# A change to a kernel

A Trainium2 kernel in raw Bass. Each change is traced through the code before it is run; then its result is given, and at the end why.

## The inputs

From the reference program:

~~~python
kernel_name = 'mk_adaln_d1_jaxref_r8_ed7e6e'
~~~

The reference program's inputs, by name, type and shape:

~~~text
L0_attn_x: float32 [16, 512, 128]
L0_attn_norm_g: float32 [128]
L0_attn_norm_b: float32 [128]
L0_attn_f_Win: float32 [512, 128]
L0_attn_f_convw: float32 [256, 1, 4]
L0_attn_f_convb: float32 [256]
L0_attn_f_Wx: float32 [40, 256]
L0_attn_f_Wdt: float32 [256, 8]
L0_attn_f_bdt: float32 [256]
L0_attn_f_Alog: float32 [256, 16]
L0_attn_f_D: float32 [256]
L0_attn_f_Wout: float32 [128, 256]
L0_attn_b_Win: float32 [512, 128]
L0_attn_b_convw: float32 [256, 1, 4]
L0_attn_b_convb: float32 [256]
L0_attn_b_Wx: float32 [40, 256]
L0_attn_b_Wdt: float32 [256, 8]
L0_attn_b_bdt: float32 [256]
L0_attn_b_Alog: float32 [256, 16]
L0_attn_b_D: float32 [256]
L0_attn_b_Wout: float32 [128, 256]
L0_ffn_gate_w: float32 [128, 8]
L0_ffn_ew1: float32 [8, 128, 256]
L0_ffn_ew2: float32 [8, 128, 256]
L0_ffn_ew3: float32 [8, 256, 128]
L0_ffn_sw1: float32 [128, 256]
L0_ffn_sw2: float32 [128, 256]
L0_ffn_sw3: float32 [256, 128]
L0_c: float32 [16, 128]
L0_wmod: float32 [128, 768]
~~~

## The kernel

This version passes the check below. Parts that the changes do not touch are left out, as marked.

~~~python
import concourse.bass as bass
from concourse import mybir
from contextlib import ExitStack
NB, T, D = 16, 512, 128
P = 128
NT = T // P
E = 2 * D
NH = E // P
N = 16
R = 8
TAPS = 4
NX = 8
NE = NX + 1
HID = 2 * D
EPS = 1e-5
STEPS = 2 * N
PAD = TAPS - 1
KINDS = 6
XN = 0
U, DTR, BCP, DT, Z, VT = 0, 2, 3, 4, 6, 8
PREP = 10
POSTF = 1 + 2 * PREP
PIECES = POSTF + NH
POSTB, PROJ, H2T, GATE, DOWN = 0, 2, 3, 4, 5
PREP_SLOT = (20, 4)
U_AT, DTR_AT, DT_AT, Z_AT, V_AT, VT_AT = 0, 3, 4, 6, 7, 8
LN_SLOT, XN_SLOT, RES_SLOT = 14, 19, 19
POST_F_SLOT = 17
POSTB_SLOT, PROJ_SLOT, FX_SLOT, LN3_SLOT, H2T_SLOT, GATE_SLOT = 1, 4, 5, 6, 8, 9
UP_SLOT, DOWN_SLOT = 9, 13
def piece(d, kind, half=0):
    return 1 + PREP * d + kind + half
def up_at(slot):
    k = slot - UP_SLOT
    return k if 0 <= k < 2 * NE else None
def down_at(slot):
    e, odd = divmod(slot - DOWN_SLOT, 2)
    return e if 0 <= e < NE and not odd else None
ORDER = [NX] + list(range(NX))
def adaln_mamba_moe(nc, t, out):
    f32, u32 = mybir.dt.float32, mybir.dt.uint32
    ALU, ACT = mybir.AluOpType, mybir.ActivationFunctionType
    ctx = ExitStack()
    with ctx:
        def sb(name, shape, dt=f32):
            return ctx.enter_context(nc.sbuf_tensor(name, shape, dt))
        def ps(name, shape):
            return ctx.enter_context(nc.psum_tensor(name, shape, f32))
        def sem(name):
            return ctx.enter_context(nc.semaphore(name))
        ident = sb("ident", [P, P])
# ... lines 52 to 59 left out
        wcT = [sb(f"wcT{d}", [D, NH, TAPS, P]) for d in range(2)]
        wzT = [sb(f"wzT{d}", [D, NH, P]) for d in range(2)]
        wxT = [sb(f"wxT{d}", [P, NH, R + 2 * N]) for d in range(2)]
        wdtT = [sb(f"wdtT{d}", [R, NH, P]) for d in range(2)]
# ... lines 64 to 88 left out
        th = sb("th", [P, 2, T])
        u = [sb(f"u{d}", [P, NH, T]) for d in range(2)]
        zs = [sb(f"zs{d}", [P, NH, T]) for d in range(2)]
        dtr = sb("dtr", [R, T])
        bc = [sb(f"bc{d}", [P, NT, 2 * N]) for d in range(2)]
        xb = sb("xb", [P, NH, T])
        ab = sb("ab", [P, NH, T])
        dt_ = [sb(f"dt{d}", [P, NH, T]) for d in range(2)]
        v = xb
        vT = [sb(f"vT{d}", [P, NT, E]) for d in range(2)]
        bt = sb("bt", [P, 2, NT, E])
        a = [sb(f"a{d}", [P, 2, NH, T]) for d in range(2)]
        h = sb("h", [P, 2, NH, T])
        acc = [sb(f"acc{d}", [P, NT, E]) for d in range(2)]
        def part(buf, rows, lo, shape):
            flat = buf.rearrange("p a b c -> p (a b c)") if len(buf.shape) == 4 else buf.rearrange("p a b -> p (a b)")
            size = 1
            for k in shape:
                size *= k
            flat = flat[0:rows, lo:lo + size]
            if len(shape) == 1:
                return flat
            if len(shape) == 2:
                return flat.rearrange("p (a b) -> p a b", b=shape[1])
            return flat.rearrange("p (a b c) -> p a b c", b=shape[1], c=shape[2])
        win_tap = [part(bt[:, :, :, :], P, d * NH * TAPS * D, [NH, TAPS, D]) for d in range(2)]
# ... lines 115 to 144 left out
        act = sb("act", [P, 2, 2, T])
        facc = sb("facc", [P, NT, D])
        osb = sb("osb", [P, NT, D])
        psB = ps("psB", [P, NH * T])
        psH = ps("psH", [P, NT * E])
        psP = ps("psP", [P, T])
        F0 = ps("F0", [P, T])
        F1 = ps("F1", [P, T])
        F2 = ps("F2", [P, T])
        mod_dram = nc.dram_tensor("mod_table", (NB, KINDS * D), f32, kind="Internal").ap()
        loaded = sem("loaded")
        const_ok = sem("const_ok")
        ident_ok = sem("ident_ok")
        taps_ok = sem("taps_ok")
        wt_tr = sem("wt_tr")
        wt_ev = sem("wt_ev")
# ... lines 161 to 173 left out
        pP_full = sem("pP_full")
        pP_free = sem("pP_free")
        th_s = sem("th_s")
        silu_s = sem("silu_s")
        sp_s = sem("sp_s")
        dt_s = sem("dt_s")
        v_s = sem("v_s")
        bt_s = sem("bt_s")
        pB_full = sem("pB_full")
        a_s = sem("a_s")
        h_s = sem("h_s")
        pH_full = sem("pH_full")
# ... lines 186 to 207 left out
        GATES = 13
        GATE_D = 6
        LOADS = 16 * 29
        MOD_STEPS = 12
        CONSTS = 8
        block = ctx.enter_context(nc.Block())
        def wait(eng, s, value):
            if not (isinstance(value, int) and value <= 0):
                eng.wait_ge(s, value)
        def passes(eng, body):
            body(0, True, False, False)
            body(1, True, True, False)
            with eng.Fori(2, NB - 1) as b:
                body(b, True, True, False)
            body(NB - 1, True, True, True)
            body(NB, False, True, True)
        @block.sync
        def _(sp):
# ... lines 226 to 257 left out
            def load(b):
                wait(sp, rN_s, 2 * b)
                sp.dma_start(x[:, :, :], t["x"][bass.ds(b, 1)].rearrange("a (k p) d -> p (a k) d", p=P))\
                    .then_inc(x_in, 16)
                row = mod_dram[bass.ds(b, 1), 0:3 * D].broadcast_to([P, 3 * D])
                sp.dma_start(modA[:, :, :].rearrange("p k d -> p (k d)"), row).then_inc(modA_in, 16)
            load(0)
            def body(b, scan, ffn, last):
                if ffn:
                    fb = b - 1
                    wait(sp, o_s, 2 * fb)
                    row = mod_dram[bass.ds(fb, 1), 2 * D:6 * D].broadcast_to([P, 4 * D])
                    sp.dma_start(modF[:, :, :].rearrange("p k d -> p (k d)"), row).then_inc(modF_in, 16)
                if scan and not last:
                    load(b + 1)
                if ffn:
                    sp.wait_ge(o_s, 2 * fb + 2)
                    sp.dma_start(out[bass.ds(fb, 1)].rearrange("a (k p) d -> p (a k) d", p=P), osb[:, :, :])\
                        .then_inc(out_d, 16)
            passes(sp, body)
            sp.wait_ge(out_d, 16 * NB)
        @block.gpsimd
        def _(pool):
# ... lines 281 to 285 left out
            g.iota(iota8[:, :], pattern=[[1, NX]], base=0, channel_multiplier=0,
                   allow_small_or_imprecise_dtypes=True).then_inc(const_ok, 1)
            g.memset(mhalf[:, :], -0.5).then_inc(const_ok, 1)
            def over_tiles(row):
                return row.unsqueeze(1).broadcast_to([P, NT, D])
            def bmul(step, d, n):
                wait(pool, pB_full, step - 1)
                if n == 0:
                    wait(pool, pP_free, PIECES * bmul.b + piece(d, VT, 1) + 1)
                g.tensor_tensor(bt[:, n % 2, :, :], vT[d][:, :, :],
                                bc[d][:, :, n:n + 1].broadcast_to([P, NT, E]), ALU.mult).then_inc(bt_s, 1)
            def rsqrt(dst, src):
                return g.tensor_tensor(dst, src, mhalf[:, :], ALU.pow)
            def norms(b, slot):
                if slot == LN_SLOT:
                    if isinstance(b, int) and b == 0:
                        pool.wait_ge(const_ok, CONSTS)
                    pool.wait_ge(lnA, 20 * b + 10)
                    rsqrt(rstd[:, :], stat[:, :, 3]).then_inc(rstdA, 1)
                if slot == LN_SLOT + 2:
                    pool.wait_ge(zA, 8 * b + 4)
                    pool.wait_ge(modA_in, 16 * b + 16)
                    wait(pool, pP_full, PIECES * (b - 1) + XN + 1)
                    g.tensor_tensor(xn[:, :, :], z1[:, :, :], over_tiles(modA[:, 1, :]), ALU.mult).then_inc(h1_s, 1)
                    pool.wait_ge(h1_s, 2 * b + 1)
                    g.tensor_tensor(z1[:, :, :], xn[:, :, :], over_tiles(modA[:, 0, :]), ALU.add).then_inc(h1_s, 1)
                if slot == LN_SLOT + 3:
                    pool.wait_ge(lnA, 20 * b + 20)
                    rsqrt(rstd[:, :], stat[:, :, 3]).then_inc(rstdA, 1)
                if slot == RES_SLOT:
                    wait(pool, rC_s, b)
                    g.tensor_tensor(rN[:, :, :], z1[:, :, :], over_tiles(modA[:, 2, :]), ALU.mult).then_inc(rN_s, 1)
                    pool.wait_ge(rN_s, 2 * b + 1)
                    pool.wait_ge(x_in, 16 * b + 16)
                    g.tensor_tensor(rN[:, :, :], rN[:, :, :], x[:, :, :], ALU.add).then_inc(rN_s, 1)
            def make_v(b, d):
                pool.wait_ge(dt_s, 2 * b + d + 1)
                wait(pool, pP_full, PIECES * (b - 1) + piece(1, VT, 1) + 1 if d == 0
                     else PIECES * b + piece(0, VT, 1) + 1)
                g.tensor_tensor(v[:, :, :], u[d][:, :, :], dt_[d][:, :, :], ALU.mult).then_inc(v_s, 1)
            def gate_y(b, d, half):
                if d == 0:
                    pool.wait_ge(pP_free, PIECES * b + POSTF + half + 1)
                    wait(pool, F2_full, (DOWN + NE) * (b - 1) + PROJ + 1)
                else:
                    pool.wait_ge(F2_free, (DOWN + 1) * b + POSTB + half + 1)
                g.tensor_tensor(yg[d][:, half, :], yt[d][:, :], zs[d][:, half, :], ALU.mult).then_inc(yg_s[d], 1)
            def ffn_side(fb, slot):
                if slot - POSTB_SLOT in (1, 2):
                    gate_y(fb, 1, slot - POSTB_SLOT - 1)
                if slot == FX_SLOT:
                    pool.wait_ge(F2_free, (DOWN + 1) * fb + PROJ + 1)
                    pool.wait_ge(rC_s, fb + 1)
                    wait(pool, o_s, 2 * fb)
                    g.tensor_tensor(x2[:, :, :], fx[:, :, :], rC[:, :, :], ALU.add).then_inc(x2_s, 1)
                if slot == LN3_SLOT:
                    pool.wait_ge(lnF, 10 * fb + 10)
                    rsqrt(rstdF[:, :], statF[:, :, 3]).then_inc(rstdF_s, 1)
                if slot == LN3_SLOT + 1:
                    pool.wait_ge(zF_s, NT * fb + NT)
                    g.tensor_tensor(fx[:, :, :], zF[:, :, :], over_tiles(modF[:, 2, :]), ALU.mult).then_inc(h2_s, 1)
                    pool.wait_ge(h2_s, 2 * fb + 1)
                    g.tensor_tensor(zF[:, :, :], fx[:, :, :], over_tiles(modF[:, 1, :]), ALU.add).then_inc(h2_s, 1)
                k = up_at(slot - 2)
                if k is not None:
                    at = 2 * NE * fb + k
                    pool.wait_ge(pf_s, at + 1)
                    pool.wait_ge(F1_free, at + 1)
                    wait(pool, F2_full, (DOWN + NE) * fb + DOWN + k // 2 - 1 if k >= 4 else (DOWN + NE) * fb)
                    g.tensor_tensor(act[:, k // 2 % 2, k % 2, :], pf[:, k % 2, :], gf[:, k % 3, :], ALU.mult)\
                        .then_inc(act_s, 1)
                if slot == STEPS - 1:
                    pool.wait_ge(facc_s, NX * NT * fb + NX * NT)
                    g.tensor_tensor(fx[:, :, :], facc[:, :, :], over_tiles(modF[:, 3, :]), ALU.mult).then_inc(o_s, 1)
                    pool.wait_ge(o_s, 2 * fb + 1)
                    wait(pool, out_d, 16 * fb)
                    g.tensor_tensor(osb[:, :, :], fx[:, :, :], x2[:, :, :], ALU.add).then_inc(o_s, 1)
            def side(b, slot, prep_b, prep_f, post_f):
                if post_f and slot - POST_F_SLOT in (1, 2):
                    gate_y(b, 0, slot - POST_F_SLOT - 1)
                if prep_f is not None:
                    norms(prep_f, slot)
                    if slot == PREP_SLOT[0] + V_AT:
                        make_v(prep_f, 0)
                if prep_b and slot == PREP_SLOT[1] + V_AT:
                    make_v(b, 1)
            for slot in range(STEPS):
                side(-1, slot, False, 0, False)
            bmul.b = 0
            bmul(0, 0, 0)
            def body(b, scan, ffn, last):
                for slot in range(STEPS):
                    if scan:
                        nxt = slot + 1
                        if nxt < STEPS:
                            bmul.b = b
                            bmul(STEPS * b + nxt, nxt // N, nxt % N)
                        elif not last:
                            bmul.b = b + 1
                            bmul(STEPS * b + nxt, 0, 0)
                    if scan:
                        side(b, slot, True, None if last else b + 1, True)
                    if ffn:
                        ffn_side(b - 1, slot)
            passes(pool, body)
        @block.scalar
        def _(act_e):
# ... lines 393 to 398 left out
            for d in range(2):
                s.activation(aneg[d][:, :, :], aneg[d][:, :, :], ACT.Copy, scale=-1.0).then_inc(halved, 1)
                s.activation(convb[d][:, :], convb[d][:, :], ACT.Copy, scale=0.5).then_inc(halved, 1)
            s.activation(w3[:, :, :, :], w3[:, :, :, :], ACT.Copy, scale=0.5).then_inc(halved, 1)
            for d in range(2):
                act_e.wait_ge(wt_tr, d + 1)
                s.activation(wcT[d][:, :, :, :], psB[:, 0:NH * TAPS * P], ACT.Copy).then_inc(wt_ev, 1)
                s.activation(wzT[d][:, :, :], psH[:, 0:NH * P], ACT.Copy).then_inc(wt_ev, 1)
                s.activation(wxT[d][:, :, :], psH[:, 2 * P:4 * P].rearrange("p (k c) -> p k c", c=P)[:, :, 0:R + 2 * N],
                             ACT.Copy).then_inc(wt_ev, 1)
                s.activation(wdtT[d][:, :, :], psH[0:R, 4 * P:6 * P], ACT.Copy).then_inc(wt_ev, 1)
                s.activation(woutT[d][:, :, :], psH[:, 6 * P:8 * P], ACT.Copy).then_inc(wt_ev, 1)
            act_e.wait_ge(c_step, 3)
            s.activation(cT[:, :], F0[:, 0:NB], ACT.Copy).then_inc(c_step, 1)
            act_e.wait_ge(halved, 7)
            def exps(step, b, d, n):
                wait(act_e, h_s, step - 1)
                if n == 0:
                    act_e.wait_ge(dt_s, 2 * b + d + 1)
                lo, hi = (1, T) if d == 0 else (0, T - 1)
                for half in range(NH):
                    s.activation(a[d][:, n % 2, half, lo:hi], dt_[d][:, half, lo:hi], ACT.Exp,
                                 scale=aneg[d][:, half, n:n + 1]).then_inc(a_s, 1)
            def take(b, pos):
                act_e.wait_ge(pP_full, PIECES * b + pos + 1)
            def silu(b, d, kind, half):
                k = 8 * b + 4 * d + (0 if kind == U else 2) + half
                take(b, piece(d, kind, half))
                wait(act_e, silu_s, k - 1)
                if kind == U:
                    s.activation(xh[:, half, :], psP[:, :], ACT.Identity, scale=0.5,
                                 bias=convb[d][:, half:half + 1]).then_inc(pP_free, 1)
                else:
                    s.activation(xh[:, half, :], psP[:, :], ACT.Copy, scale=0.5).then_inc(pP_free, 1)
                act_e.wait_ge(pP_free, PIECES * b + piece(d, kind, half) + 1)
                s.activation(th[:, half, :], xh[:, half, :], ACT.Tanh).then_inc(th_s, 1)
            def prep(b, d, k):
                if k - U_AT in (0, 1):
                    silu(b, d, U, k - U_AT)
                if k == DTR_AT:
                    take(b, piece(d, DTR))
                    s.activation(dtr[:, :], psP[0:R, :], ACT.Copy).then_inc(pP_free, 1)
                    take(b, piece(d, BCP))
                    s.activation(bc[d][:, :, :], psP[:, 0:NT * 2 * N], ACT.Copy).then_inc(pP_free, 1)
                if k - DT_AT in (0, 1):
                    half = k - DT_AT
                    q = 5 * (2 * b + d)
                    take(b, piece(d, DT, half))
                    wait(act_e, dt_s, 2 * b + d)
                    wait(act_e, pP_free, PIECES * b + piece(0, VT, 1) + 1 if d else PIECES * (b - 1) + piece(1, VT, 1) + 1)
                    s.activation(xb[:, half, :], psP[:, :], ACT.Identity,
                                 bias=bdt[d][:, half:half + 1]).then_inc(pP_free, 1)
                    act_e.wait_ge(pP_free, PIECES * b + piece(d, DT, half) + 1)
                    s.activation(ab[:, half, :], xb[:, half, :], ACT.Abs).then_inc(sp_s, 1)
                    act_e.wait_ge(sp_s, q + 2 * half + 1)
                    s.activation(ab[:, half, :], ab[:, half, :], ACT.Exp, scale=-1.0).then_inc(sp_s, 1)
                    if half == 1:
                        act_e.wait_ge(sp_s, q + 4)
                        s.activation(ab[:, :, :], ab[:, :, :], ACT.Ln, bias=1.0).then_inc(sp_s, 1)
                if k - VT_AT in (0, 1):
                    half = k - VT_AT
                    take(b, piece(d, VT, half))
                    s.activation(vT[d][:, :, half * P:half * P + P], psP[:, :].rearrange("p (k c) -> p k c", c=P),
                                 ACT.Copy).then_inc(pP_free, 1)
                if k - Z_AT in (0, 1):
                    silu(b, d, Z, k - Z_AT)
            def side(b, slot, prep_b, prep_f):
                if prep_f is not None:
                    if slot == XN_SLOT:
                        take(prep_f, XN)
                        s.activation(xnT[:, PAD:PAD + T], psP[:, :], ACT.Identity, scale=norm[:, 0:1],
                                     bias=norm[:, 1:2]).then_inc(pP_free, 1)
                    prep(prep_f, 0, slot - PREP_SLOT[0])
                if prep_b:
                    prep(b, 1, slot - PREP_SLOT[1])
            def ffn_side(fb, slot):
                if slot == H2T_SLOT:
                    act_e.wait_ge(F2_full, (DOWN + NE) * fb + H2T + 1)
                    s.activation(h2T[:, :], F2[:, :], ACT.Copy).then_inc(F2_free, 1)
                if slot == GATE_SLOT + 2:
                    act_e.wait_ge(gate_s, GATES * fb + GATE_D)
                    s.activation(ge[:, :], gd[:, :], ACT.Exp).then_inc(ge_s, 1)
                k = up_at(slot)
                if k is not None:
                    at = 2 * NE * fb + k
                    act_e.wait_ge(F0_full, at + 1)
                    wait(act_e, pf_s, at - 1)
                    s.activation(tf[:, k % 2, :], F0[:, :], ACT.Tanh, scale=0.5).then_inc(F0_free, 1)
                    s.activation(hf[:, k % 2, :], F0[:, :], ACT.Copy).then_inc(F0_free, 1)
                    act_e.wait_ge(F1_full, at + 1)
                    wait(act_e, act_s, at - 2)
                    s.activation(gf[:, k % 3, :], F1[:, :], ACT.Copy).then_inc(F1_free, 1)
                if down_at(slot) == 0:
                    act_e.wait_ge(F2_full, (DOWN + NE) * fb + DOWN + 1)
                    wait(act_e, o_s, 2 * fb)
                    s.activation(facc[:, :, :], F2[:, :], ACT.Copy).then_inc(F2_free, 1)
# ... lines 495 to 498 left out
            def body(b, scan, ffn, last):
                for slot in range(STEPS):
                    nxt = slot + 1
                    if scan and nxt < STEPS:
                        exps(STEPS * b + nxt, b, nxt // N, nxt % N)
                    elif scan and not last:
                        exps(STEPS * b + nxt, b + 1, 0, 0)
                    if scan:
                        if slot == FX_SLOT + 2:
                            wait(act_e, x2_s, b)
                            act_e.wait_ge(rN_s, 2 * b + 2)
                            s.activation(rC[:, :, :], rN[:, :, :], ACT.Copy).then_inc(rC_s, 1)
                        side(b, slot, True, None if last else b + 1)
                    if ffn:
                        ffn_side(b - 1, slot)
            passes(act_e, body)
        @block.vector
        def _(dve):
            w = nc.vector
            w.memset(xnT[:, 0:PAD], 0.0).then_inc(const_ok, 1)
            w.memset(xnT[:, PAD + T:], 0.0).then_inc(const_ok, 1)
            for ring in range(2):
                w.memset(a[0][:, ring, :, 0:1], 0.0).then_inc(const_ok, 1)
                w.memset(a[1][:, ring, :, T - 1:T], 0.0).then_inc(const_ok, 1)
            dve.wait_ge(loaded, LOADS)
            for d in range(2):
                for half in range(NH):
                    for j in range(TAPS):
                        w.tensor_scalar(win_tap[d][:, half, j, :], win_nat[d][:, half, :],
                                        convw[d][:, half, j:j + 1], None, ALU.mult).then_inc(taps_ok, 1)
            dve.wait_ge(c_step, 1)
            w.scalar_tensor_tensor(c_silu[:, :], c_th[:, :], 1.0, c_nat[:, :], ALU.add, ALU.mult).then_inc(c_step, 1)
# ... lines 531 to 540 left out
            w.tensor_scalar(gabs[:, :, :], gabs[:, :, :], 0.25, None, ALU.max).then_inc(mod_v, 1)
            w.tensor_scalar(gsgn[:, :, :], gsgn[:, :, :], -1.0, None, ALU.add).then_inc(mod_v, 1)
            dve.wait_ge(mod_v, KINDS + 4)
            for k in range(2):
                w.tensor_tensor(mod[:, 2 + 3 * k, :], gsgn[:, k, :], gabs[:, k, :], ALU.mult).then_inc(mod_v, 1)
            dve.wait_ge(mod_v, MOD_STEPS)
            def scan(step, d, n):
                dve.wait_ge(pB_full, step + 1)
                dve.wait_ge(a_s, NH * (step + 1))
                wait(dve, pH_full, step - 1)
                order = slice(None) if d == 0 else slice(None, None, -1)
                w.tensor_tensor_scan(h[:, n % 2, :, :].rearrange("p k t -> p (k t)")[:, order],
                                     a[d][:, n % 2, :, :].rearrange("p k t -> p (k t)")[:, order],
                                     psB[:, order], 0.0, ALU.mult, ALU.add).then_inc(h_s, 1)
            def read_out(step, d, n, b):
                dve.wait_ge(pH_full, step + 1)
                wait(dve, acc_s, NT * step)
                if n == 0:
                    if d == 0:
                        wait(dve, pP_full, PIECES * (b - 1) + POSTF + NH)
                    else:
                        wait(dve, F2_full, (DOWN + NE) * (b - 1) + POSTB + NH)
                for i in range(NT):
                    dst, src = acc[d][:, i, :], psH[:, i * E:i * E + E]
                    c = bc[d][:, i, N + n:N + n + 1]
                    if n == 0:
                        w.tensor_scalar(dst, src, c, None, ALU.mult).then_inc(acc_s, 1)
                    else:
                        w.scalar_tensor_tensor(dst, src, c, dst, ALU.mult, ALU.add).then_inc(acc_s, 1)
            def statistics(x_, st_, stat_, sig, q):
                for i in range(NT):
# ... lines 572 to 583 left out
            def normalize(dst, x_, stat_, rstd_, sig):
                for i in range(NT):
                    w.tensor_scalar(dst[:, i, :], x_[:, i, :], stat_[:, i, 2:3], rstd_[:, i:i + 1],
                                    ALU.subtract, ALU.mult).then_inc(sig, 1)
            def norms(b, slot):
                if slot == LN_SLOT:
                    dve.wait_ge(x_in, 16 * b + 16)
                    wait(dve, zA, 8 * b)
                    statistics(x, st, stat, lnA, 20 * b)
                if slot == LN_SLOT + 1:
                    dve.wait_ge(rstdA, 2 * b + 1)
                    wait(dve, rN_s, 2 * b)
                    normalize(z1, x, stat, rstd, zA)
                if slot == LN_SLOT + 3:
                    dve.wait_ge(h1_s, 2 * b + 2)
                    dve.wait_ge(zA, 8 * b + 4)
                    statistics(z1, st, stat, lnA, 20 * b + 10)
                if slot == LN_SLOT + 4:
                    dve.wait_ge(rstdA, 2 * b + 2)
                    normalize(xn, z1, stat, rstd, zA)
            def silu(b, d, kind, half):
                k = 8 * b + 4 * d + (0 if kind == U else 2) + half
                dve.wait_ge(th_s, k + 1)
                wait(dve, yg_s[d], NH * b)
                dst = (u if kind == U else zs)[d][:, half, :]
                w.scalar_tensor_tensor(dst, th[:, half, :], 1.0, xh[:, half, :], ALU.add, ALU.mult).then_inc(silu_s, 1)
            def prep(b, d, k):
                if k - U_AT in (1, 2):
                    silu(b, d, U, k - U_AT - 1)
                if k == DT_AT + 2:
                    dve.wait_ge(sp_s, 5 * (2 * b + d) + 5)
                    w.scalar_tensor_tensor(dt_[d][:, :, :], xb[:, :, :], 0.0, ab[:, :, :], ALU.max, ALU.add)\
                        .then_inc(dt_s, 1)
                if k - Z_AT in (1, 2):
                    silu(b, d, Z, k - Z_AT - 1)
            def skip_add(b, d, half):
                if d == 0:
                    dve.wait_ge(pP_full, PIECES * b + POSTF + half + 1)
                    src, sig = psP, pP_free
                else:
                    dve.wait_ge(F2_full, (DOWN + NE) * b + POSTB + half + 1)
                    src, sig = F2, F2_free
                wait(dve, yg_s[d], NH * b + half)
                w.scalar_tensor_tensor(yt[d][:, :], u[d][:, half, :], skip[d][:, half:half + 1], src[:, :],
                                       ALU.mult, ALU.add).then_inc(sig, 1)
# ... lines 629 to 701 left out
            def side(b, slot, prep_b, prep_f, post_f):
                if post_f and slot in (POST_F_SLOT, POST_F_SLOT + 1):
                    skip_add(b, 0, slot - POST_F_SLOT)
                if prep_f is not None:
                    norms(prep_f, slot)
                    prep(prep_f, 0, slot - PREP_SLOT[0])
                if prep_b:
                    prep(b, 1, slot - PREP_SLOT[1])
            for slot in range(STEPS):
                side(-1, slot, False, 0, False)
            dve.wait_ge(const_ok, CONSTS)
            def body(b, scan_, ffn, last):
                for slot in range(STEPS):
                    step = STEPS * b + slot
                    if scan_:
                        scan(step, slot // N, slot % N)
                    if slot > 0 and scan_:
                        read_out(step - 1, (slot - 1) // N, (slot - 1) % N, b)
                    elif slot == 0 and ffn:
                        read_out(step - 1, 1, N - 1, b - 1)
                    if scan_:
                        side(b, slot, True, None if last else b + 1, True)
                    if ffn:
                        ffn_side(b - 1, slot)
            passes(dve, body)
        @block.tensor
        def _(pe):
# ... lines 729 to 731 left out
            for d in range(2):
                pe.wait_ge(taps_ok, NH * TAPS * (d + 1))
                if d:
                    pe.wait_ge(wt_ev, 5)
                for half in range(NH):
                    for j in range(TAPS):
                        col = (half * TAPS + j) * P
                        m.transpose(psB[:, col:col + P], win_tap[d][:, half, j, :], ident[:, :])
                    m.transpose(psH[:, half * P:half * P + P], win_nat[d][:, NH + half, :], ident[:, :])
                    k = R + 2 * N
                    m.transpose(psH[:, (2 + half) * P:(2 + half) * P + k], wx_nat[d][:, half * P:half * P + P],
# ... lines 743 to 750 left out
            m.matmul(F0[0:NB, :], cT[:, :], wmod[:, 0:T], start=True, stop=True)
            m.matmul(F1[0:NB, 0:2 * D], cT[:, :], wmod[:, T:KINDS * D], start=True, stop=True).then_inc(mod_mm, 1)
            pe.wait_ge(mod_v, KINDS)
            pe.wait_ge(wt_ev, 10)
            pe.wait_ge(halved, 7)
            def tr_b(step, n):
                pe.wait_ge(bt_s, step + 1)
                wait(pe, h_s, step)
                for half in range(NH):
                    for i in range(NT):
                        last = m.transpose(psB[:, half * T + i * P:half * T + i * P + P],
                                           bt[:, n % 2, i, half * P:half * P + P], ident[:, :])
                last.then_inc(pB_full, 1)
            def tr_h(step, n):
                pe.wait_ge(h_s, step + 1)
                wait(pe, acc_s, NT * step)
                for i in range(NT):
                    for half in range(NH):
                        last = m.transpose(psH[:, i * E + half * P:i * E + half * P + P],
                                           h[:, n % 2, half, i * P:i * P + P], ident[:, :])
                last.then_inc(pH_full, 1)
            def prep(b, d, k):
                def open_piece(kind, half=0):
                    wait(pe, pP_free, PIECES * b + piece(d, kind, half))
                if k - U_AT in (0, 1):
                    k -= U_AT
                    open_piece(U, k)
                    for j in range(TAPS):
                        lo = j if d == 0 else 2 * PAD - j
                        last = m.matmul(psP[:, :], wcT[d][:, k, j, :], xnT[:, lo:lo + T],
                                        start=(j == 0), stop=(j == TAPS - 1))
                    last.then_inc(pP_full, 1)
                    return
                if k == DTR_AT:
                    pe.wait_ge(silu_s, 8 * b + 4 * d + 2)
                    open_piece(DTR)
                    for half in range(NH):
                        last = m.matmul(psP[0:R, :], wxT[d][:, half, 0:R], u[d][:, half, :],
                                        start=(half == 0), stop=(half == NH - 1))
                    last.then_inc(pP_full, 1)
                    open_piece(BCP)
                    for i in range(NT):
                        for half in range(NH):
                            last = m.matmul(psP[:, i * 2 * N:(i + 1) * 2 * N], u[d][:, half, i * P:i * P + P],
                                            wxT[d][:, half, R:R + 2 * N], start=(half == 0), stop=(half == NH - 1))
                    last.then_inc(pP_full, 1)
                if k - DT_AT in (0, 1):
                    open_piece(DT, k - DT_AT)
                    m.matmul(psP[:, :], wdtT[d][:, k - DT_AT, :], dtr[:, :], start=True, stop=True).then_inc(pP_full, 1)
                if k - VT_AT in (0, 1):
                    pe.wait_ge(v_s, 2 * b + d + 1)
                    open_piece(VT, k - VT_AT)
                    for i in range(NT):
                        last = m.transpose(psP[:, i * P:i * P + P], v[:, k - VT_AT, i * P:i * P + P], ident[:, :])
                    last.then_inc(pP_full, 1)
                if k - Z_AT in (0, 1):
                    open_piece(Z, k - Z_AT)
                    m.matmul(psP[:, :], wzT[d][:, k - Z_AT, :], xnT[:, PAD:PAD + T], start=True, stop=True)\
                        .then_inc(pP_full, 1)
            def side(b, slot, prep_b, prep_f, post_f):
                if post_f and slot in (POST_F_SLOT, POST_F_SLOT + 1):
                    half = slot - POST_F_SLOT
                    pe.wait_ge(acc_s, NT * (STEPS * b + N))
                    wait(pe, pP_free, PIECES * b + POSTF + half)
                    for i in range(NT):
                        last = m.transpose(psP[:, i * P:i * P + P], acc[0][:, i, half * P:half * P + P], ident[:, :])
                    last.then_inc(pP_full, 1)
                if prep_f is not None:
                    if slot == XN_SLOT:
                        pe.wait_ge(zA, 8 * prep_f + 8)
                        wait(pe, pP_free, PIECES * prep_f)
                        for i in range(NT):
                            last = m.transpose(psP[:, i * P:i * P + P], xn[:, i, :], ident[:, :])
                        last.then_inc(pP_full, 1)
                    prep(prep_f, 0, slot - PREP_SLOT[0])
                if prep_b:
                    prep(b, 1, slot - PREP_SLOT[1])
            def ffn_side(fb, slot):
                free = (DOWN + 1) * fb
                if slot - POSTB_SLOT in (0, 1):
                    half = slot - POSTB_SLOT
                    if half == 0:
                        pe.wait_ge(acc_s, NT * (STEPS * fb + STEPS))
                        wait(pe, facc_s, NX * NT * fb)
                    else:
                        pe.wait_ge(F2_free, free + POSTB + half)
                    for i in range(NT):
                        last = m.transpose(F2[:, i * P:i * P + P], acc[1][:, i, half * P:half * P + P], ident[:, :])
                    last.then_inc(F2_full, 1)
                k = up_at(slot)
                if k is not None:
                    x_, half = ORDER[k // 2], k % 2
                    at = 2 * NE * fb + k
                    if k == 0:
                        pe.wait_ge(F2_free, free + H2T + 1)
                    wait(pe, F0_free, 2 * at)
                    m.matmul(F0[:, :], w1[:, x_, half * P:half * P + P], h2T[:, :], start=True, stop=True)\
                        .then_inc(F0_full, 1)
                    wait(pe, F1_free, at)
                    m.matmul(F1[:, :], w2[:, x_, half * P:half * P + P], h2T[:, :], start=True, stop=True)\
                        .then_inc(F1_full, 1)
# ... lines 852 to 888 left out
            def body(b, scan_, ffn, last):
                for slot in range(STEPS):
                    step = STEPS * b + slot
                    if scan_:
                        tr_b(step, slot % N)
                    if ffn:
                        ffn_side(b - 1, slot)
                    if (slot > 0 and scan_) or (slot == 0 and ffn):
                        tr_h(step - 1, (slot - 1) % N)
                    if ffn:
                        ffn_late(b - 1, slot)
                    if scan_:
                        side(b, slot, True, None if last else b + 1, True)
            passes(pe, body)
_NAMES = {
# ... lines 904 to 907 left out
_DIR = ["Win", "convw", "convb", "Wx", "Wdt", "bdt", "Alog", "D", "Wout"]
def kernel(**inputs):
# ... lines 910 to 915 left out
    def given(name):
        arr = _np.ascontiguousarray(inputs[name])
        arrays[f"in_{name}"] = arr
        return nc.dram_tensor(f"in_{name}", arr.shape, _mybir.dt.from_np(arr.dtype), kind="ExternalInput").ap()
# ... lines 920 to 922 left out
    out = nc.dram_tensor("out_x", (NB, T, D), _mybir.dt.float32, kind="ExternalOutput").ap()
# ... lines 924 to 927 left out
~~~

## The check

Each version is built for the chip and then run in the instruction-level simulator with its race detector on. The run must end, and the outputs must be finite and agree with the reference within bounds. A version can fail by a data race, a semaphore race, a deadlock, NaN or inf, wrong values, a read of memory that it has not written, or a refusal by the build. The simulator fills memory that was never written with NaN and refuses most reads of bytes that still belong to an earlier tile.

## Change 1, to the kernel above

~~~diff
--- before.py
+++ after.py
@@ -17,13 +17,13 @@
 PAD = TAPS - 1
 KINDS = 6
 XN = 0
-U, DTR, BCP, DT, Z, VT = 0, 2, 3, 4, 6, 8
-PREP = 10
+U, XD, CP, DT, Z = 0, 2, 3, 4, 6
+PREP = 8
 POSTF = 1 + 2 * PREP
 PIECES = POSTF + NH
 POSTB, PROJ, H2T, GATE, DOWN = 0, 2, 3, 4, 5
 PREP_SLOT = (20, 4)
-U_AT, DTR_AT, DT_AT, Z_AT, V_AT, VT_AT = 0, 3, 4, 6, 7, 8
+U_AT, XD_AT, DT_AT, Z_AT, V_AT = 0, 3, 4, 6, 7
 LN_SLOT, XN_SLOT, RES_SLOT = 14, 19, 19
 POST_F_SLOT = 17
 POSTB_SLOT, PROJ_SLOT, FX_SLOT, LN3_SLOT, H2T_SLOT, GATE_SLOT = 1, 4, 5, 6, 8, 9
@@ -89,15 +89,15 @@
         th = sb("th", [P, 2, T])
         u = [sb(f"u{d}", [P, NH, T]) for d in range(2)]
         zs = [sb(f"zs{d}", [P, NH, T]) for d in range(2)]
-        dtr = sb("dtr", [R, T])
-        bc = [sb(f"bc{d}", [P, NT, 2 * N]) for d in range(2)]
+        xd = sb("xd", [R + N, T])
+        cc = [sb(f"cc{d}", [P, NT, N]) for d in range(2)]
         xb = sb("xb", [P, NH, T])
         ab = sb("ab", [P, NH, T])
         dt_ = [sb(f"dt{d}", [P, NH, T]) for d in range(2)]
-        v = xb
-        vT = [sb(f"vT{d}", [P, NT, E]) for d in range(2)]
-        bt = sb("bt", [P, 2, NT, E])
-        a = [sb(f"a{d}", [P, 2, NH, T]) for d in range(2)]
+        v = [sb(f"v{d}", [P, NH, T]) for d in range(2)]
+        bb = sb("bb", [P, 2, 2, T])
+        bt = sb("bt", [P, 2, NH, T])
+        zero = sb("zero", [P, NH, 1])
         h = sb("h", [P, 2, NH, T])
         acc = [sb(f"acc{d}", [P, NT, E]) for d in range(2)]
         def part(buf, rows, lo, shape):
@@ -145,12 +145,13 @@
         act = sb("act", [P, 2, 2, T])
         facc = sb("facc", [P, NT, D])
         osb = sb("osb", [P, NT, D])
-        psB = ps("psB", [P, NH * T])
+        psA = ps("psA", [P, NH * T])
         psH = ps("psH", [P, NT * E])
         psP = ps("psP", [P, T])
         F0 = ps("F0", [P, T])
         F1 = ps("F1", [P, T])
         F2 = ps("F2", [P, T])
+        b_dram = nc.dram_tensor("b_rows", (2, N, T), f32, kind="Internal").ap()
         mod_dram = nc.dram_tensor("mod_table", (NB, KINDS * D), f32, kind="Internal").ap()
         loaded = sem("loaded")
         const_ok = sem("const_ok")
@@ -178,8 +179,9 @@
         sp_s = sem("sp_s")
         dt_s = sem("dt_s")
         v_s = sem("v_s")
+        brow_out = sem("brow_out")
+        bb_in = sem("bb_in")
         bt_s = sem("bt_s")
-        pB_full = sem("pB_full")
         a_s = sem("a_s")
         h_s = sem("h_s")
         pH_full = sem("pH_full")
@@ -209,7 +211,7 @@
         GATE_D = 6
         LOADS = 16 * 29
         MOD_STEPS = 12
-        CONSTS = 8
+        CONSTS = 5
         block = ctx.enter_context(nc.Block())
         def wait(eng, s, value):
             if not (isinstance(value, int) and value <= 0):
@@ -261,8 +263,38 @@
                     .then_inc(x_in, 16)
                 row = mod_dram[bass.ds(b, 1), 0:3 * D].broadcast_to([P, 3 * D])
                 sp.dma_start(modA[:, :, :].rearrange("p k d -> p (k d)"), row).then_inc(modA_in, 16)
+            def rows_out(b, d):
+                sp.wait_ge(pP_free, PIECES * b + piece(d, XD) + 1)
+                sp.dma_start(b_dram[d], xd[R:R + N, :]).then_inc(brow_out, 16)
+            def rows_in(b, d, pair):
+                used = 2 * (N * b + N * d // 2 + pair - 1)
+                if pair == 0:
+                    sp.wait_ge(brow_out, 16 * (2 * b + d + 1))
+                wait(sp, bt_s, used)
+                src = b_dram[d, 2 * pair:2 * pair + 2, :].rearrange("n t -> (n t)").unsqueeze(0)
+                sp.dma_start(bb[:, pair % 2, :, :].rearrange("p n t -> p (n t)"), src.broadcast_to([P, 2 * T]))\
+                    .then_inc(bb_in, 16)
             load(0)
+            rows_out(0, 0)
+            rows_in(0, 0, 0)
+            rows_in(0, 0, 1)
             def body(b, scan, ffn, last):
+                for slot in range(STEPS):
+                    if scan and slot == PREP_SLOT[1] + XD_AT + 1:
+                        rows_out(b, 1)
+                    if scan and not last and slot == PREP_SLOT[0] + XD_AT + 1:
+                        rows_out(b + 1, 0)
+                    if slot % 2 == 0:
+                        step = slot + 4
+                        if scan and step < STEPS:
+                            rows_in(b, step // N, step % N // 2)
+                        elif scan and not last:
+                            rows_in(b + 1, 0, (step - STEPS) // 2)
+                    if slot == 0:
+                        early(b, scan, ffn, last)
+                    if slot == STEPS - 1:
+                        late(b, scan, ffn, last)
+            def early(b, scan, ffn, last):
                 if ffn:
                     fb = b - 1
                     wait(sp, o_s, 2 * fb)
@@ -270,7 +302,9 @@
                     sp.dma_start(modF[:, :, :].rearrange("p k d -> p (k d)"), row).then_inc(modF_in, 16)
                 if scan and not last:
                     load(b + 1)
+            def late(b, scan, ffn, last):
                 if ffn:
+                    fb = b - 1
                     sp.wait_ge(o_s, 2 * fb + 2)
                     sp.dma_start(out[bass.ds(fb, 1)].rearrange("a (k p) d -> p (a k) d", p=P), osb[:, :, :])\
                         .then_inc(out_d, 16)
@@ -289,11 +323,14 @@
             def over_tiles(row):
                 return row.unsqueeze(1).broadcast_to([P, NT, D])
             def bmul(step, d, n):
-                wait(pool, pB_full, step - 1)
+                wait(pool, h_s, step - 1)
                 if n == 0:
-                    wait(pool, pP_free, PIECES * bmul.b + piece(d, VT, 1) + 1)
-                g.tensor_tensor(bt[:, n % 2, :, :], vT[d][:, :, :],
-                                bc[d][:, :, n:n + 1].broadcast_to([P, NT, E]), ALU.mult).then_inc(bt_s, 1)
+                    pool.wait_ge(v_s, bmul.unit)
+                if n % 2 == 0:
+                    pool.wait_ge(bb_in, 8 * (step + 2))
+                g.tensor_tensor(bt[:, n % 2, :, :], v[d][:, :, :],
+                                bb[:, n // 2 % 2, n % 2, :].unsqueeze(1).broadcast_to([P, NH, T]),
+                                ALU.mult).then_inc(bt_s, 1)
             def rsqrt(dst, src):
                 return g.tensor_tensor(dst, src, mhalf[:, :], ALU.pow)
             def norms(b, slot):
@@ -320,9 +357,8 @@
                     g.tensor_tensor(rN[:, :, :], rN[:, :, :], x[:, :, :], ALU.add).then_inc(rN_s, 1)
             def make_v(b, d):
                 pool.wait_ge(dt_s, 2 * b + d + 1)
-                wait(pool, pP_full, PIECES * (b - 1) + piece(1, VT, 1) + 1 if d == 0
-                     else PIECES * b + piece(0, VT, 1) + 1)
-                g.tensor_tensor(v[:, :, :], u[d][:, :, :], dt_[d][:, :, :], ALU.mult).then_inc(v_s, 1)
+                wait(pool, bt_s, STEPS * (b - 1) + N * (d + 1))
+                g.tensor_tensor(v[d][:, :, :], u[d][:, :, :], dt_[d][:, :, :], ALU.mult).then_inc(v_s, 1)
             def gate_y(b, d, half):
                 if d == 0:
                     pool.wait_ge(pP_free, PIECES * b + POSTF + half + 1)
@@ -371,17 +407,17 @@
                     make_v(b, 1)
             for slot in range(STEPS):
                 side(-1, slot, False, 0, False)
-            bmul.b = 0
+            bmul.unit = 1
             bmul(0, 0, 0)
             def body(b, scan, ffn, last):
                 for slot in range(STEPS):
                     if scan:
                         nxt = slot + 1
                         if nxt < STEPS:
-                            bmul.b = b
+                            bmul.unit = 2 * b + 1 + nxt // N
                             bmul(STEPS * b + nxt, nxt // N, nxt % N)
                         elif not last:
-                            bmul.b = b + 1
+                            bmul.unit = 2 * b + 3
                             bmul(STEPS * b + nxt, 0, 0)
                     if scan:
                         side(b, slot, True, None if last else b + 1, True)
@@ -402,7 +438,7 @@
             s.activation(w3[:, :, :, :], w3[:, :, :, :], ACT.Copy, scale=0.5).then_inc(halved, 1)
             for d in range(2):
                 act_e.wait_ge(wt_tr, d + 1)
-                s.activation(wcT[d][:, :, :, :], psB[:, 0:NH * TAPS * P], ACT.Copy).then_inc(wt_ev, 1)
+                s.activation(wcT[d][:, :, :, :], psA[:, 0:NH * TAPS * P], ACT.Copy).then_inc(wt_ev, 1)
                 s.activation(wzT[d][:, :, :], psH[:, 0:NH * P], ACT.Copy).then_inc(wt_ev, 1)
                 s.activation(wxT[d][:, :, :], psH[:, 2 * P:4 * P].rearrange("p (k c) -> p k c", c=P)[:, :, 0:R + 2 * N],
                              ACT.Copy).then_inc(wt_ev, 1)
@@ -412,12 +448,14 @@
             s.activation(cT[:, :], F0[:, 0:NB], ACT.Copy).then_inc(c_step, 1)
             act_e.wait_ge(halved, 7)
             def exps(step, b, d, n):
-                wait(act_e, h_s, step - 1)
+                wait(act_e, h_s, step)
+                lo, hi, first = (1, T, 0) if d == 0 else (0, T - 1, T - 1)
+                decay = psA[:, :].rearrange("p (k t) -> p k t", t=T)
                 if n == 0:
                     act_e.wait_ge(dt_s, 2 * b + d + 1)
-                lo, hi = (1, T) if d == 0 else (0, T - 1)
+                    s.activation(decay[:, :, first:first + 1], zero[:, :, :], ACT.Copy).then_inc(a_s, 1)
                 for half in range(NH):
-                    s.activation(a[d][:, n % 2, half, lo:hi], dt_[d][:, half, lo:hi], ACT.Exp,
+                    s.activation(decay[:, half, lo:hi], dt_[d][:, half, lo:hi], ACT.Exp,
                                  scale=aneg[d][:, half, n:n + 1]).then_inc(a_s, 1)
             def take(b, pos):
                 act_e.wait_ge(pP_full, PIECES * b + pos + 1)
@@ -435,17 +473,17 @@
             def prep(b, d, k):
                 if k - U_AT in (0, 1):
                     silu(b, d, U, k - U_AT)
-                if k == DTR_AT:
-                    take(b, piece(d, DTR))
-                    s.activation(dtr[:, :], psP[0:R, :], ACT.Copy).then_inc(pP_free, 1)
-                    take(b, piece(d, BCP))
-                    s.activation(bc[d][:, :, :], psP[:, 0:NT * 2 * N], ACT.Copy).then_inc(pP_free, 1)
+                if k == XD_AT:
+                    take(b, piece(d, XD))
+                    wait(act_e, brow_out, 16 * (2 * b + d))
+                    s.activation(xd[:, :], psP[0:R + N, :], ACT.Copy).then_inc(pP_free, 1)
+                    take(b, piece(d, CP))
+                    s.activation(cc[d][:, :, :], psP[:, 0:NT * N], ACT.Copy).then_inc(pP_free, 1)
                 if k - DT_AT in (0, 1):
                     half = k - DT_AT
                     q = 5 * (2 * b + d)
                     take(b, piece(d, DT, half))
                     wait(act_e, dt_s, 2 * b + d)
-                    wait(act_e, pP_free, PIECES * b + piece(0, VT, 1) + 1 if d else PIECES * (b - 1) + piece(1, VT, 1) + 1)
                     s.activation(xb[:, half, :], psP[:, :], ACT.Identity,
                                  bias=bdt[d][:, half:half + 1]).then_inc(pP_free, 1)
                     act_e.wait_ge(pP_free, PIECES * b + piece(d, DT, half) + 1)
@@ -455,11 +493,6 @@
                     if half == 1:
                         act_e.wait_ge(sp_s, q + 4)
                         s.activation(ab[:, :, :], ab[:, :, :], ACT.Ln, bias=1.0).then_inc(sp_s, 1)
-                if k - VT_AT in (0, 1):
-                    half = k - VT_AT
-                    take(b, piece(d, VT, half))
-                    s.activation(vT[d][:, :, half * P:half * P + P], psP[:, :].rearrange("p (k c) -> p k c", c=P),
-                                 ACT.Copy).then_inc(pP_free, 1)
                 if k - Z_AT in (0, 1):
                     silu(b, d, Z, k - Z_AT)
             def side(b, slot, prep_b, prep_f):
@@ -517,9 +550,7 @@
             w = nc.vector
             w.memset(xnT[:, 0:PAD], 0.0).then_inc(const_ok, 1)
             w.memset(xnT[:, PAD + T:], 0.0).then_inc(const_ok, 1)
-            for ring in range(2):
-                w.memset(a[0][:, ring, :, 0:1], 0.0).then_inc(const_ok, 1)
-                w.memset(a[1][:, ring, :, T - 1:T], 0.0).then_inc(const_ok, 1)
+            w.memset(zero[:, :, :], 0.0).then_inc(const_ok, 1)
             dve.wait_ge(loaded, LOADS)
             for d in range(2):
                 for half in range(NH):
@@ -544,14 +575,14 @@
             for k in range(2):
                 w.tensor_tensor(mod[:, 2 + 3 * k, :], gsgn[:, k, :], gabs[:, k, :], ALU.mult).then_inc(mod_v, 1)
             dve.wait_ge(mod_v, MOD_STEPS)
-            def scan(step, d, n):
-                dve.wait_ge(pB_full, step + 1)
-                dve.wait_ge(a_s, NH * (step + 1))
+            def scan(step, d, n, unit):
+                dve.wait_ge(a_s, NH * (step + 1) + unit)
+                dve.wait_ge(bt_s, step + 1)
                 wait(dve, pH_full, step - 1)
                 order = slice(None) if d == 0 else slice(None, None, -1)
-                w.tensor_tensor_scan(h[:, n % 2, :, :].rearrange("p k t -> p (k t)")[:, order],
-                                     a[d][:, n % 2, :, :].rearrange("p k t -> p (k t)")[:, order],
-                                     psB[:, order], 0.0, ALU.mult, ALU.add).then_inc(h_s, 1)
+                w.tensor_tensor_scan(h[:, n % 2, :, :].rearrange("p k t -> p (k t)")[:, order], psA[:, order],
+                                     bt[:, n % 2, :, :].rearrange("p k t -> p (k t)")[:, order],
+                                     0.0, ALU.mult, ALU.add).then_inc(h_s, 1)
             def read_out(step, d, n, b):
                 dve.wait_ge(pH_full, step + 1)
                 wait(dve, acc_s, NT * step)
@@ -562,7 +593,7 @@
                         wait(dve, F2_full, (DOWN + NE) * (b - 1) + POSTB + NH)
                 for i in range(NT):
                     dst, src = acc[d][:, i, :], psH[:, i * E:i * E + E]
-                    c = bc[d][:, i, N + n:N + n + 1]
+                    c = cc[d][:, i, n:n + 1]
                     if n == 0:
                         w.tensor_scalar(dst, src, c, None, ALU.mult).then_inc(acc_s, 1)
                     else:
@@ -714,7 +745,7 @@
                 for slot in range(STEPS):
                     step = STEPS * b + slot
                     if scan_:
-                        scan(step, slot // N, slot % N)
+                        scan(step, slot // N, slot % N, 2 * b + 1 + slot // N)
                     if slot > 0 and scan_:
                         read_out(step - 1, (slot - 1) // N, (slot - 1) % N, b)
                     elif slot == 0 and ffn:
@@ -736,7 +767,7 @@
                 for half in range(NH):
                     for j in range(TAPS):
                         col = (half * TAPS + j) * P
-                        m.transpose(psB[:, col:col + P], win_tap[d][:, half, j, :], ident[:, :])
+                        m.transpose(psA[:, col:col + P], win_tap[d][:, half, j, :], ident[:, :])
                     m.transpose(psH[:, half * P:half * P + P], win_nat[d][:, NH + half, :], ident[:, :])
                     k = R + 2 * N
                     m.transpose(psH[:, (2 + half) * P:(2 + half) * P + k], wx_nat[d][:, half * P:half * P + P],
@@ -753,14 +784,6 @@
             pe.wait_ge(mod_v, KINDS)
             pe.wait_ge(wt_ev, 10)
             pe.wait_ge(halved, 7)
-            def tr_b(step, n):
-                pe.wait_ge(bt_s, step + 1)
-                wait(pe, h_s, step)
-                for half in range(NH):
-                    for i in range(NT):
-                        last = m.transpose(psB[:, half * T + i * P:half * T + i * P + P],
-                                           bt[:, n % 2, i, half * P:half * P + P], ident[:, :])
-                last.then_inc(pB_full, 1)
             def tr_h(step, n):
                 pe.wait_ge(h_s, step + 1)
                 wait(pe, acc_s, NT * step)
@@ -781,28 +804,22 @@
                                         start=(j == 0), stop=(j == TAPS - 1))
                     last.then_inc(pP_full, 1)
                     return
-                if k == DTR_AT:
+                if k == XD_AT:
                     pe.wait_ge(silu_s, 8 * b + 4 * d + 2)
-                    open_piece(DTR)
+                    open_piece(XD)
                     for half in range(NH):
-                        last = m.matmul(psP[0:R, :], wxT[d][:, half, 0:R], u[d][:, half, :],
+                        last = m.matmul(psP[0:R + N, :], wxT[d][:, half, 0:R + N], u[d][:, half, :],
                                         start=(half == 0), stop=(half == NH - 1))
                     last.then_inc(pP_full, 1)
-                    open_piece(BCP)
+                    open_piece(CP)
                     for i in range(NT):
                         for half in range(NH):
-                            last = m.matmul(psP[:, i * 2 * N:(i + 1) * 2 * N], u[d][:, half, i * P:i * P + P],
-                                            wxT[d][:, half, R:R + 2 * N], start=(half == 0), stop=(half == NH - 1))
+                            last = m.matmul(psP[:, i * N:(i + 1) * N], u[d][:, half, i * P:i * P + P],
+                                            wxT[d][:, half, R + N:R + 2 * N], start=(half == 0), stop=(half == NH - 1))
                     last.then_inc(pP_full, 1)
                 if k - DT_AT in (0, 1):
                     open_piece(DT, k - DT_AT)
-                    m.matmul(psP[:, :], wdtT[d][:, k - DT_AT, :], dtr[:, :], start=True, stop=True).then_inc(pP_full, 1)
-                if k - VT_AT in (0, 1):
-                    pe.wait_ge(v_s, 2 * b + d + 1)
-                    open_piece(VT, k - VT_AT)
-                    for i in range(NT):
-                        last = m.transpose(psP[:, i * P:i * P + P], v[:, k - VT_AT, i * P:i * P + P], ident[:, :])
-                    last.then_inc(pP_full, 1)
+                    m.matmul(psP[:, :], wdtT[d][:, k - DT_AT, :], xd[0:R, :], start=True, stop=True).then_inc(pP_full, 1)
                 if k - Z_AT in (0, 1):
                     open_piece(Z, k - Z_AT)
                     m.matmul(psP[:, :], wzT[d][:, k - Z_AT, :], xnT[:, PAD:PAD + T], start=True, stop=True)\
@@ -889,8 +906,6 @@
             def body(b, scan_, ffn, last):
                 for slot in range(STEPS):
                     step = STEPS * b + slot
-                    if scan_:
-                        tr_b(step, slot % N)
                     if ffn:
                         ffn_side(b - 1, slot)
                     if (slot > 0 and scan_) or (slot == 0 and ffn):
~~~

### Trace

1. The hunks in order.
- Constants: pieces become U, XD, CP, DT, Z; `PREP = 8`, so PIECES is 19. The VT slots go.
- Buffers: `dtr`/`bc` become `xd` [24, 512] and `cc`; `v` becomes two own tensors; `vT` and `a` go; `bb` [P,2,2,T] and `zero` arrive; `bt` is [P,2,NH,T].
- PSUM and DRAM: `psB` is renamed `psA` (2 banks); `b_dram` is added.
- Semaphores: `brow_out` and `bb_in` added, `pB_full` removed; `CONSTS = 5`.
- sync: `rows_out`, `rows_in`, and the body split over slots.
- gpsimd: `bmul` multiplies `v[d]` by `bb`; `make_v` has a new wait.
- scalar: weights come from `psA`; `exps` writes `psA`; XD/CP evacuations are new; the VT evacuation and its xb wait go.
- vector: one memset; `scan` reads `psA` and `bt`; `read_out` uses `cc`.
- tensor: `psA` transposes, XD/CP matmuls, no `tr_b`, no VT.

2. Space and constants. Per partition, `a` (16 KiB), `vT` (8 KiB) and `bc` (1 KiB) leave; `v` (8), `bb` (8) and `cc` (0.5) arrive, so the total falls. `win_tap` needs 2048 elements of `bt`, and 2*2*512 = 2048. PSUM stays at 2+2+4 = 8 banks. const_ok gets 2 from gpsimd and 3 from vector, which is 5. Closed.

3. Piece order. For b=0: XN 0, U 1 and 2, XD 3, CP 4, DT 5 and 6, Z 7 and 8; d=1 runs from 9 to 16; POSTF is 17 and 18. Slots issue U at k=0,1, XD and CP at 3, DT at 4,5, Z at 6,7, and XN of the next b at slot 19 after POSTF at 17,18. Counts agree. `wxT` columns 0:24 give dt and B, 24:40 give C. CP fills 4*16 columns of one bank; each accumulation group ends before the next `start`, so clearing the bank's bits harms none.

4. Can the decay in `psA` be stale or uncounted? Step 0 makes one Copy and two Exps, so a_s = 3; scan(0) waits `NH * (step + 1) + unit` = 2+1. Step 16 ends at 34+2 = 36, and the wait is 36. Step 32 ends at 69, and the wait is 66+3. Column 0 (d=0) or T-1 (d=1) is zeroed at n=0, and later Exps leave it alone. `wait(act_e, h_s, step)` puts each rewrite after the previous scan. `zero` is covered: gpsimd waits `const_ok, CONSTS` before the first rstdA, and dt_s descends from that. The initial weight reads of `psA` precede PE's `wt_ev, 10`, from which pP_full and then the first exps follow.

5. Is the scan legal? Its inputs are `psA` in PSUM and `bt` in SBUF, with h in SBUF. The Trainium skill's PSUM page allows VectorE at most one tensor input from PSUM, and there is one. gpsimd operands `v`, `bb` and `bt` are all SBUF.

6. Does dropping VT lose an ordering? `xb` is guarded by `wait(act_e, dt_s, 2 * b + d)`, and v no longer aliases it. `dt_[d]` and `u[d]` are read by make_v. The next vector write of them follows scans that wait `bt_s, step + 1`, and bmul at n=0 waits `v_s`, so make_v is finished. `v[d]` is rewritten after `bt_s, STEPS * (b - 1) + N * (d + 1)`. `cc[0]` is rewritten after PE's POSTF wait on acc_s; `cc[1]` after POSTB's. `bt` slots are freed by h_s at step-1.

7. `xd` and `b_dram`. XD evacuation waits `brow_out, 16 * (2 * b + d)`, so the earlier row DMA has finished reading. rows_out waits for that evacuation, so brow_out has one DMA in flight at a time. rows_in pair 0 waits for 16*(2b+d+1), covering the DRAM read after write.

8. Deadlock? Sync waits at slot 8 for scalar's slot 7, which needs bt_s 8 and hence pair 3, issued at sync slot 2. Pair 0 of d=1 is issued at slot 12 and used by gpsimd slot 15. Pair 0 of b+1 is issued at slot 28, before gpsimd's slot 31 bmul. `late` waits o_s at slot 31, after pairs 0 and 1 of the next batch. `exps` at slot s needs scan(s), whose inputs come from earlier slots and pH_full of tr_h(s-2), issued at PE slot s-1. No cycle appears in the printed lines; ffn_late is left out and is not judged.

9. Does `bb_in` identify the pair bmul needs? The wait is `bb_in, 8 * (step + 2)`: 16 at step 0, 32 at step 2, 16(p+1) for pair p. The arithmetic is right for an ordered stream. The preamble issues `rows_in(0, 0, 0)` and `rows_in(0, 0, 1)` in succession. For pair 0 `used` is -2, and for pair 1 it is 0; both waits are omitted. So two DMAs are in flight, each adding 16 to `bb_in`, and step 0 waits for 16.

10. Does anything order these increments? Both come from sync, but the Trainium skill's DMA page says completion is not FIFO per issuing engine, and that two in-flight DMAs sharing one semaphore can fill each other's count; it asks for one semaphore per in-flight slot. Pair 1's increments may therefore meet the wait for 16 while pair 0 has not landed, and bmul(0) would read `bb[:, 0]` too early. Nothing in rows_in waits on bb_in.

11. The middle trip. Pair p waits `bt_s` = 2(p-1), meaning pair p-2 was consumed. For p=2 that is bt_s ≥ 2; at that point bb_in 16 has passed, but pair 1 need not have landed. Pair 2 then flies beside pair 1, and the wait for 32 at step 2 can be met by 16 + pair 2's 16. The overlap recurs through the batch loop. The last batch's final pairs overlap likewise. Correct totals do not separate them.

12. The neighbouring semaphores show the difference: load(b) waits `rN_s, 2 * b` before reusing x_in and modA_in, and osb's rewrite waits `out_d`, so each has one DMA outstanding. `loaded` is waited at its full total. Only bb_in mixes two outstanding transfers with an intermediate wait.

13. Weighing. Layout, PSUM, a_s counts and the removed chains all close. The remaining fault is the intermediate bb_in wait, ambiguous from step 0. It also implies a possible early read of `bb`, but its root is a wait that different increments can satisfy. A semaphore race is the forecast; it would escape only if the detector takes one queue's DMAs as completing in order.

Verdict before the run: it fails with a semaphore race (chance of passing: 20 in 100).

### Result

The version failed with a semaphore race.

~~~text
SemaphoreRace: Pool (I-407) waits for semaphore $127 bb_in >= 16, which can be met by SP (I-89) (incremented it to 16) and also by SP (I-90) (incremented it to 32): on hardware the wait may pass after either.
~~~

## Trying a fix

Steps 9 to 11 found it: Pool I-407 is the wait for 16 on `bb_in`; SP I-89 and I-90 are the two `rows_in` DMAs of the preamble. A repair needs counts kept apart: one semaphore per slot of `bb` preserves the two-pair prefetch.

~~~diff
--- before.py
+++ after.py
@@ -181,5 +181,5 @@
         v_s = sem("v_s")
         brow_out = sem("brow_out")
-        bb_in = sem("bb_in")
+        bb_in = [sem(f"bb_in{k}") for k in range(2)]
         bt_s = sem("bt_s")
         a_s = sem("a_s")
@@ -274,5 +274,5 @@
                 src = b_dram[d, 2 * pair:2 * pair + 2, :].rearrange("n t -> (n t)").unsqueeze(0)
                 sp.dma_start(bb[:, pair % 2, :, :].rearrange("p n t -> p (n t)"), src.broadcast_to([P, 2 * T]))\
-                    .then_inc(bb_in, 16)
+                    .then_inc(bb_in[pair % 2], 16)
             load(0)
             rows_out(0, 0)
@@ -328,5 +328,5 @@
                     pool.wait_ge(v_s, bmul.unit)
                 if n % 2 == 0:
-                    pool.wait_ge(bb_in, 8 * (step + 2))
+                    pool.wait_ge(bb_in[n // 2 % 2], 4 * (step + 4 - n % 4))
                 g.tensor_tensor(bt[:, n % 2, :, :], v[d][:, :, :],
                                 bb[:, n // 2 % 2, n % 2, :].unsqueeze(1).broadcast_to([P, NH, T]),
~~~

The waits become 16 on each semaphore at steps 0 and 2, then 32 at steps 4 and 6. Each half has eight pairs, so slot parity carries over. The `bt_s` wait in `rows_in` orders a slot's next increment after Pool's previous wait there. One more semaphore is used. The main risk is a second fault that the early stop hid, in the new chains around `psA`, `b_dram` or left-out lines; a pass is more likely. Chance of passing: 82 in 100.

The patched version passed the check.

The pass confirms that separate counts remove the reported race and that nothing else in the patched program trips the check; the patched version was not run on a chip. The patch cures the fault: `bt_s` keeps a slot's next DMA behind the consumption of its previous pair, so each semaphore has one transfer outstanding. It costs one more semaphore and gives up neither the two-pair prefetch nor any part of the change.

## Why change 1 failed

The deciding rule is on the Trainium skill's page "DMA: Bandwidth & Descriptors": completion is not FIFO per issuing engine, and each in-flight slot needs its own semaphore. Before the change no DMA fed `bmul`: ScalarE evacuated `vT` and `bc`, and Pool waited on the compute count `pP_free`.

A chip can be harmed: that page reports stale words from this sharing on trn2. This kernel on a chip is not run.

The trace in hindsight. Steps 9 to 11 decided it, and they hold: two unguarded preamble DMAs on `bb_in`, the lack of FIFO completion, and the same overlap in the loop.

Step 12's "Only bb_in mixes" rests partly on left-out lines, since the wait on `modF_in` is not printed. Step 8 left `ffn_late` unjudged.

The pass of the patched version also settles, for the checker, the deadlock, `psA` and removed-VT doubts of steps 4, 6 and 8.

To carry over. When DMAs share a semaphore, as in a prefetch into a two-slot buffer, count the transfers that can be in flight on it at every intermediate wait. If two can be, even from one queue, give each slot its own semaphore and check that the slot's previous transfer is consumed before the next is issued. Issuing the later transfer only after the earlier one has landed would also make the wait safe, but it gives up the overlap of the two.
